# A change to a kernel

A Trainium2 kernel in raw Bass. Each change is traced through the code before it is run; then its result is given, and at the end why.

## The inputs

From the reference program:

~~~python
kernel_name = 'mk_flamingo_gated_d2_seqx_r4_58bd3a'
~~~

The reference program's inputs, by name, type and shape:

~~~text
x: float32 [8, 100, 512]
ctx_2048: float32 [8, 361, 512]
g_xattn: float32 [2]
g_ffn: float32 [2]
L0_xattn_wq: float32 [512, 2048]
L0_xattn_wk: float32 [512, 512]
L0_xattn_wv: float32 [512, 512]
L0_xattn_wo: float32 [2048, 512]
L0_xattn_wk_ctx: float32 [512, 512]
L0_xattn_wv_ctx: float32 [512, 512]
L0_xattn_q_norm_w: float32 [128]
L0_xattn_k_norm_w: float32 [128]
L0_ffn_w_fc: float32 [1280, 512]
L0_ffn_w_proj: float32 [512, 1280]
L1_xattn_Wq: float32 [512, 512]
L1_xattn_bq: float32 [512]
L1_xattn_Wkv: float32 [512, 1024]
L1_xattn_bkv: float32 [1024]
L1_xattn_Wp: float32 [512, 512]
L1_xattn_bp: float32 [512]
L1_ffn_gate_w: float32 [16, 512]
L1_ffn_w1: float32 [16, 512, 352]
L1_ffn_w2: float32 [16, 352, 512]
L1_ffn_sw1: float32 [1, 512, 352]
L1_ffn_sw2: float32 [1, 352, 512]
~~~

## The kernel

This version passes the check below. Parts that the changes do not touch are left out, as marked.

~~~python
from contextlib import ExitStack
# ... lines 2 to 7 stand in the diff
AX = mybir.AxisListType.X
NB, T, D = 8, 100, 512
SC = 361
KC = D // 128
CROWS = (128, 128, 105)
NC = len(CROWS)
COFF = (0, 128, 256)
HQ, HKV, HD = 16, 4, 128
REP = HQ // HKV
KEYS0 = SC + T
ROWS0 = CROWS + (T,)
OFF0 = COFF + (SC,)
EPS_LN, EPS_RMS = 1e-5, 1e-6
NEG = -1e30
FH = 1280
FC = FH // 128
HALF = NB // 2
H1, D1 = 16, 32
KEYS1 = NB * SC
MAGIC = 12582912.0
# ... lines 28 to 36 stand in the diff
                            pattern=[[-1, 128]], channel_multiplier=1).then_inc(done_sem, 1)
def layer0_attention(nc, env, x, ctxT, wq, wk, wv, wo, wkc, wvc, qw, kw, cos, sin, gates):
    X, ident, gate = env["X"], env["ident"], env["gate"]
    with ExitStack() as ctx:
        def sb(name, shape, dt=F32):
            return ctx.enter_context(nc.sbuf_tensor("a_" + name, shape, dt))
        def ps(name, shape, dt=F32):
            return ctx.enter_context(nc.psum_tensor("a_" + name, shape, dt))
        def sem(name):
            return ctx.enter_context(nc.semaphore("a_" + name))
        wq_sb = sb("wq", [128, KC, HQ * HD])
        wk_sb, wv_sb = sb("wk", [128, KC, HKV * HD]), sb("wv", [128, KC, HKV * HD])
        wkc_sb, wvc_sb = sb("wkc", [128, KC, HKV * HD]), sb("wvc", [128, KC, HKV * HD])
        wo_sb = sb("wo", [128, HQ, D])
        ctx_sb = sb("ctx", [128, KC, SC])
        xn, xnT = sb("xn", [T, D]), sb("xnT", [128, KC, T])
        stats, mv = sb("stats", [T, 6]), sb("mv", [T, NB, 2])
        std, rstd = sb("std", [T, NB, 1]), sb("rstd", [T, NB, 1])
        eps_ln, eps_rms = sb("eps_ln", [128, 1]), sb("eps_rms", [128, 1])
        cos_sb, sin_sb = sb("cos", [T, HD]), sb("sin", [T, HD])
        qw_sb, kw_sb = sb("qw", [T, HD]), sb("kw", [128, HD])
        qcos, qsin = sb("qcos", [T, HD]), sb("qsin", [T, HD])
        kcos, ksin = sb("kcos", [T, HD]), sb("ksin", [T, HD])
        sq = sb("sq", [128, 2, 512])
        t1, t2 = sb("t1", [T, 512]), sb("t2", [T, 512])
        qr = sb("qr", [T, HQ * HD])
        kr = sb("kr", [128, 4, HKV * HD])
        qss, kss = sb("qss", [T, HQ]), sb("kss", [128, 4 * HKV])
        qsr, ksr = sb("qsr", [T, HQ]), sb("ksr", [128, 4 * HKV])
        qscale, nqscale = sb("qscale", [T, HQ]), sb("nqscale", [T, HQ])
        kscale = sb("kscale", [128, 4 * HKV])
        qT = sb("qT", [128, HQ, T])
        kT = sb("kT", [128, HKV, KEYS0])
        v_sb = sb("v", [128, 4, HKV * HD])
        identb, mask = sb("identb", [T, T], BF16), sb("mask", [T, T], BF16)
        mx, nm = sb("mx", [T, HQ]), sb("nm", [T, HQ])
        den, rden = sb("den", [T, HQ]), sb("rden", [T, HQ])
# ... lines 74 to 80 left out
        pV, pY = ps("pV", [128, 512]), ps("pY", [128, 512])
        x_in, wkc_in, wq_in, wk_in, wv_in, wvc_in, wo_in, small_in = (
            sem(n) for n in ("x_in", "wkc_in", "wq_in", "wk_in", "wv_in", "wvc_in", "wo_in", "small_in"))
        ctx_in = sem("ctx_in")
        const_ready, mask_ready = sem("const_ready"), sem("mask_ready")
        table_ready = sem("table_ready")
        var_ready, std_ready, xn_ready = sem("var_ready"), sem("std_ready"), sem("xn_ready")
        piece_full = sem("piece_full")
        piece_dve = sem("piece_dve")
        piece_act = sem("piece_act")
        turn_full = sem("turn_full")
        turn_free = sem("turn_free")
        sqrt_done, k_scaled = sem("sqrt_done"), sem("k_scaled")
        s_full, nm_ready = sem("s_full"), sem("nm_ready")
        exp_done = sem("exp_done")
        p_ready = sem("p_ready")
        pv_full = sem("pv_full")
        av_done = sem("av_done")
        y_full, y_done = sem("y_full"), sem("y_done")
        gate_ready = sem("gate_ready")
        PIECES, DVEP, ACTP, TURNS = 13, 9, 12, 24
        XT, Q0, KS, K0, VS, V0 = 0, 1, 5, 6, 9, 10
        SLOT = {0: XT, 1: 1, 3: 2, 5: 3, 7: 4, 9: 5, 11: 6, 13: 7, 15: 8}
        block = ctx.enter_context(nc.Block())
        @block.sync
        def _(sp):
            sp.dma_start(X[0:T], x.rearrange("b p d -> p b d")).then_inc(x_in, 16)
            sp.dma_start(ctx_sb[:], ctxT[0]).then_inc(ctx_in, 16)
            for dst, src in ((cos_sb, cos), (sin_sb, sin), (qw_sb, qw.partition_broadcast(T)),
                             (kw_sb, kw.partition_broadcast(128)), (g_sb, gates.partition_broadcast(128))):
                sp.dma_start(dst[:], src).then_inc(small_in, 16)
            for dst, src, done in ((wq_sb, wq, wq_in), (wk_sb, wk, wk_in), (wkc_sb, wkc, wkc_in),
                                   (wv_sb, wv, wv_in), (wvc_sb, wvc, wvc_in), (wo_sb, wo, wo_in)):
                sp.dma_start(dst[:], src.rearrange("(c p) n -> p c n", p=128)).then_inc(done, 16)
            with sp.Fori(1, NB) as b:
                sp.wait_ge(piece_full, PIECES * b)
# ... lines 117 to 123 stand in the diff
            nc.gpsimd.affine_select(out=mask[:], in_=mask[:], compare_op=ALU.is_ge, fill=NEG, base=0,
                                    pattern=[[-1, T]], channel_multiplier=1)
            nc.gpsimd.affine_select(out=identb[:], in_=identb[:], compare_op=ALU.not_equal, fill=1.0, base=0,
                                    pattern=[[-1, T]], channel_multiplier=1).then_inc(mask_ready, 1)
        @block.tensor
        def _(pe):
            def piece(u, j, first=False):
                if j >= 2:
                    before, w = j - 2, u
                else:
                    before, w = PIECES - 1 - j, None if first else u - 1
                    assert (PIECES - 1) % 2 == 0
                    before = {0: 12, 1: 11}[j]
                if w is not None:
                    if before <= K0 + 2:
                        pe.wait_ge(piece_dve, DVEP * w + before + 1)
                    if before >= 1:
                        pe.wait_ge(piece_act, ACTP * w + before)
                out = pR[j % 2]
                if j == XT:
                    pe.wait_ge(xn_ready, u + 1)
                    for c in range(KC):
                        mm = nc.tensor.transpose(out[:, c * T:(c + 1) * T], xn[:, c * 128:(c + 1) * 128],
                                                 ident[0:T, 0:T])
                    mm.then_inc(piece_full, 1)
                    return
                if j <= KS or j == VS:
                    pe.wait_ge(piece_dve, DVEP * u + XT + 1)
                    n, lhs = T, [xnT[:, c, :] for c in range(KC)]
                else:
                    k = j - (K0 if j < VS else V0)
                    pe.wait_ge(ctx_in, 16 * (u + 1))
                    n, lhs = CROWS[k], [ctx_sb[:, c, COFF[k]:COFF[k] + CROWS[k]] for c in range(KC)]
                if j < KS:
                    pe.wait_ge(wq_in, 16)
                    rhs = [wq_sb[:, c, (j - 1) * 512:j * 512] for c in range(KC)]
                else:
                    w_sb, w_in = ((wk_sb, wk_in) if j == KS else (wkc_sb, wkc_in) if j < VS else
                                  (wv_sb, wv_in) if j == VS else (wvc_sb, wvc_in))
                    pe.wait_ge(w_in, 16)
# ... lines 164 to 167 left out
            def turns_and_values(b):
                pe.wait_ge(piece_dve, DVEP * b + KS)
                for g in range(HKV):
                    pe.wait_ge(turn_free, TURNS * b + g + 1)
                    for r in range(REP):
                        h = REP * g + r
                        mm = nc.tensor.transpose(pT[g % 2][:, r * T:(r + 1) * T], qr[:, h * HD:(h + 1) * HD],
                                                 ident[0:T, 0:T])
# ... lines 176 to 179 left out
                for g in range(HKV):
                    pe.wait_ge(turn_free, TURNS * b + 4 + g + 1)
                    for c in range(4):
                        n = ROWS0[c]
                        mm = nc.tensor.transpose(pT[g % 2][:, OFF0[c]:OFF0[c] + n], kr[0:n, c, g * HD:(g + 1) * HD],
                                                 ident[0:n, 0:n])
# ... lines 186 to 193 left out
            def turn_probs(b, h):
                pe.wait_ge(p_ready, HQ * b + h + 1)
                pe.wait_ge(turn_free, TURNS * b + 8 + h + 1)
                for c in range(4):
                    n = ROWS0[c]
                    mm = nc.tensor.transpose(pT[h % 2][0:n, c * T:(c + 1) * T], P[:, h % 3, OFF0[c]:OFF0[c] + n],
                                             ident[0:T, 0:T])
# ... lines 201 to 219 left out
            def batch(b, more):
                turns_and_values(b)
                for i in range(HQ + 5):
                    if i < HQ:
                        scores(b, i)
                    if more and i in SLOT:
# ... lines 226 to 232 left out
            pe.sem_inc(pv_full, 2)
            pe.wait_ge(const_ready, 1)
# ... lines 235 to 241 left out
        def _(act):
# ... lines 243 to 249 left out
            def batch(b, more):
                for g in range(HKV):
                    act.wait_ge(turn_full, TURNS * b + g + 1)
                    nc.scalar.copy(qT[:, REP * g:REP * (g + 1), :],
# ... lines 254 to 257 left out
                for j in range(VS, VS + 4):
# ... lines 259 to 261 left out
                    nc.scalar.copy(v_sb[0:n, c, :], pR[j % 2][0:n, :]).then_inc(piece_act, 1)
                for g in range(HKV):
                    act.wait_ge(turn_full, TURNS * b + 4 + g + 1)
                    nc.scalar.copy(kT[:, g, :], pT[g % 2][:, 0:KEYS0]).then_inc(turn_free, 1)
                for i in range(HQ + 2):
# ... lines 267 to 270 left out
                    if more and SLOT.get(i, XT) != XT:
                        squares(b + 1, SLOT[i])
                    if i >= 2:
# ... lines 274 to 277 left out
                        nc.scalar.copy(PTs[:, h // REP % 2, :, h % REP * T:(h % REP + 1) * T],
                                       pT[h % 2][:, 0:4 * T].rearrange("p (c t) -> p c t", c=4)).then_inc(turn_free, 1)
            act.sem_inc(turn_free, 2)
            act.sem_inc(exp_done, 2)
# ... lines 282 to 291 left out
        def _(dve):
            def normalise(b):
                nc.vector.tensor_scalar(xn[:], X[0:T, b, :], mv[:, b, 0:1], rstd[:, b, :], ALU.subtract, ALU.mult)\
# ... lines 295 to 329 left out
            def batch(b, more):
# ... lines 331 to 343 left out
                if more:
                    normalise(b + 1)
                dve.drain()
                for i in range(HQ + 5):
# ... lines 348 to 360 left out
                    if more and i in SLOT:
# ... lines 362 to 374 left out
            dve.sem_inc(av_done, 1)
            dve.sem_inc(y_done, 1)
# ... lines 377 to 383 left out
            dve.sem_inc(gate_ready, 1)
# ... lines 385 to 395 left out
            dve.sem_inc(var_ready, 1)
# ... lines 397 to 406 left out
def layer0_ffn(nc, env, w_fcT, w_projT):
    X, ident, gate = env["X"], env["ident"], env["gate"]
    N = HALF * T
    with ExitStack() as ctx:
        def sb(name, shape, dt=F32):
            return ctx.enter_context(nc.sbuf_tensor("b_" + name, shape, dt))
        def ps(name, shape, dt=F32):
            return ctx.enter_context(nc.psum_tensor("b_" + name, shape, dt))
        def sem(name):
            return ctx.enter_context(nc.semaphore("b_" + name))
        wf, wp = sb("wf", [128, KC * FH]), sb("wp", [128, FC * D])
        below = sb("below", [128, KC * FH], BF16)
        qf, qp = sb("qf", [128, KC, FH], BF16), sb("qp", [128, FC, D], BF16)
# ... lines 420 to 424 left out
        xn = sb("xn", [T, 2, D])
        xrest = sb("xrest", [128, 2, KC * T])
        xp = sb("xp", [128, 3, KC, NB * T], BF16)
        relu, hid, rest = sb("relu", [128, 2, N]), sb("hid", [128, 2, N]), sb("rest", [128, 2, N])
        hp = sb("hp", [128, 3, FC, N], BF16)
        pX = [ps(f"pX{i}", [128, 512]) for i in range(2)]
        pH = [ps(f"pH{i}", [128, 512]) for i in range(2)]
        pO = [ps(f"pO{i}", [128, 512]) for i in range(2)]
        pM = ps("pM", [128, 512])
        w_in = [sem("wf_in"), sem("wp_in")]
# ... lines 435 to 446 left out
        def _(sp):
            for i, (dst, src) in enumerate(((wf, w_fcT), (wp, w_projT))):
                sp.dma_start(dst[:].rearrange("p (c n) -> p c n", n=src.shape[1]),
                             src.rearrange("(c p) n -> p c n", p=128)).then_inc(w_in[i], 16)
        @block.tensor
        def _(pe):
            for b in range(NB):
# ... lines 454 to 456 left out
                for c in range(KC):
                    mm = nc.tensor.transpose(pX[b % 2][:, c * T:(c + 1) * T], xn[:, b % 2, c * 128:(c + 1) * 128],
                                             ident[0:T, 0:T])
# ... lines 460 to 465 left out
            with pe.Fori(0, 2) as f:
                for m in range(FC):
                    pe.wait_ge(relu_ready, FC * f + m + 1)
                    k = 0
                    for p in range(3):
                        for c in range(KC):
                            mm = nc.tensor.matmul(pH[m % 2][:, 0:N], qf[:, c, m * 128:(m + 1) * 128],
                                                  xp[:, p, c, bass.ts(f, N)], start=(k == 0), stop=(k == 3 * KC - 1))
# ... lines 474 to 477 left out
                for j in range(HALF):
                    pe.wait_ge(o_done, HALF * f + j + 1)
# ... lines 480 to 487 left out
        def _(act):
            act.sem_inc(relu_ready, 2)
            act.wait_ge(var_ready, 1)
            nc.scalar.activation(std[:], mv[:, :, 1:2], ACT.Sqrt, bias=eps[:]).then_inc(std_ready, 1)
            def high(b):
                act.wait_ge(x_full, b + 1)
                nc.scalar.copy(xp[:, 0, :, b * T:(b + 1) * T], pX[b % 2][:, 0:KC * T].rearrange("p (c t) -> p c t", c=KC))\
                    .then_inc(xhi_ready, 1)
            def middle(b):
                act.wait_ge(xrest_ready, b + 1)
                nc.scalar.copy(xp[:, 1, :, b * T:(b + 1) * T], xrest[:, b % 2, :].rearrange("p (c t) -> p c t", c=KC))\
# ... lines 499 to 504 left out
            for i, w in enumerate((wf, wp)):
                act.wait_ge(w_in[i], 16)
# ... lines 507 to 509 left out
            with act.Fori(0, 2) as f:
                for m in range(FC + 2):
                    if m < FC:
                        act.wait_ge(h_full, FC * f + m + 1)
                        act.wait_ge(sq_ready, FC * f + m + 1)
                        nc.scalar.activation(relu[:, m % 2, :], pH[m % 2][:, 0:N], ACT.Relu).then_inc(relu_ready, 1)
                    if 1 <= m <= FC:
                        act.wait_ge(sq_ready, 2 + FC * f + m)
                        nc.scalar.copy(hp[:, 0, m - 1, :], hid[:, (m - 1) % 2, :]).then_inc(hi_ready, 1)
                    if m >= 2:
                        act.wait_ge(rest_ready, 2 + FC * f + m - 1)
                        nc.scalar.copy(hp[:, 1, m - 2, :], rest[:, (m - 2) % 2, :]).then_inc(mid_ready, 1)
        @block.vector
        def _(dve):
            dve.sem_inc(o_done, 2)
# ... lines 525 to 531 left out
            dve.sem_inc(var_ready, 1)
# ... lines 533 to 535 left out
            def normalise(b):
                if b >= 2:
                    dve.wait_ge(x_full, b - 1)
                nc.vector.tensor_scalar(xn[:, b % 2, :], X[0:T, b, :], mv[:, b, 0:1], rstd[:, b, :],
                                        ALU.subtract, ALU.mult).then_inc(xn_ready, 1)
            def rest_of(b):
                dve.wait_ge(xhi_ready, b + 1)
                nc.vector.tensor_tensor(xrest[:, b % 2, :].rearrange("p (c t) -> p c t", c=KC),
                                        pX[b % 2][:, 0:KC * T].rearrange("p (c t) -> p c t", c=KC),
                                        xp[:, 0, :, b * T:(b + 1) * T], ALU.subtract).then_inc(xrest_ready, 1)
            def low(b):
                dve.wait_ge(xmid_ready, b + 1)
                dve.wait_ge(xrest_ready, b + 1)
                nc.vector.tensor_tensor(xp[:, 2, :, b * T:(b + 1) * T], xrest[:, b % 2, :].rearrange("p (c t) -> p c t", c=KC),
                                        xp[:, 1, :, b * T:(b + 1) * T], ALU.subtract).then_inc(xlo_ready, 1)
# ... lines 551 to 560 left out
            nc.vector.tensor_scalar(mean[:], pM[:, 0:2], 1.0 / (FH * D), 1e-5, ALU.mult, ALU.max)
# ... lines 562 to 569 left out
            for i, (w, q) in enumerate(((wf, qf), (wp, qp))):
                dve.wait_ge(w_in[i], 16)
                nc.vector.tensor_scalar(below[:], w[:], nthr[:, i:i + 1], None, ALU.is_lt)
                dve.drain()
                nc.vector.scalar_tensor_tensor(q[:].rearrange("p c n -> p (c n)"), w[:], thr[:, i:i + 1], below[:],
                                               ALU.is_gt, ALU.subtract).then_inc(q_ready, 1)
                dve.drain()
            dve.sem_inc(sq_ready, 2)
            dve.sem_inc(rest_ready, 2)
            dve.sem_inc(lo_ready, 2)
            with dve.Fori(0, 2) as f:
                for m in range(FC + 2):
# ... lines 582 to 586 left out
                    if 1 <= m <= FC:
# ... lines 588 to 590 left out
                        nc.vector.tensor_tensor(rest[:, (m - 1) % 2, :], hid[:, (m - 1) % 2, :], hp[:, 0, m - 1, :],
                                                ALU.subtract).then_inc(rest_ready, 1)
                    if m >= 2:
                        dve.wait_ge(mid_ready, FC * f + m - 1)
                        dve.wait_ge(rest_ready, 2 + FC * f + m - 1)
                        nc.vector.tensor_tensor(hp[:, 2, m - 2, :], rest[:, (m - 2) % 2, :], hp[:, 1, m - 2, :],
                                                ALU.subtract).then_inc(lo_ready, 1)
                for j in range(HALF):
                    dve.wait_ge(o_full, HALF * f + j + 1)
                    nc.vector.scalar_tensor_tensor(X[0:T, HALF * f + j, :], pO[j % 2][0:T, :], scale[0:T, :],
                                                   X[0:T, HALF * f + j, :], ALU.mult, ALU.add).then_inc(o_done, 1)
# ... lines 602 to 609 left out
def layer1_context(nc, env, ctxT, Wkv, bkv):
# ... lines 611 to 613 left out
    with ExitStack() as ctx:
        def sb(name, shape, dt=F32):
            return ctx.enter_context(nc.sbuf_tensor("c_" + name, shape, dt))
        def ps(name, shape, dt=F32):
            return ctx.enter_context(nc.psum_tensor("c_" + name, shape, dt))
        def sem(name):
            return ctx.enter_context(nc.semaphore("c_" + name))
# ... lines 621 to 624 left out
        Vf = sb("Vf", [128, NCH, D])
        bias = sb("bias", [128, 2 * D])
        kb, kq, rest = sb("kb", [128, D]), sb("kq", [128, D]), sb("rest", [128, D])
        absv = sb("absv", [128, D])
        amax, step, inv = sb("amax", [128, H1]), sb("step", [128, H1]), sb("inv", [128, H1])
        k3 = sb("k3", [128, 2, H1, 3 * D1], BF16)
        vmax, vall, vinv = sb("vmax", [128, D]), sb("vall", [128, D]), sb("vinv", [128, D])
# ... lines 632 to 636 left out
        w_in, bias_in, ident_ready = sem("w_in"), sem("bias_in"), sem("ident_ready")
# ... lines 638 to 643 left out
        turned = sem("turned")
# ... lines 645 to 650 left out
        def _(sp):
            sp.dma_start(ctx_sb[0], ctxT[0]).then_inc(ctx_in[0], 16)
            sp.dma_start(wkv, Wkv.rearrange("(c p) n -> p c n", p=128)).then_inc(w_in, 16)
# ... lines 654 to 668 left out
        def _(pe):
            def turn(w, k):
# ... lines 671 to 678 left out
                mm.then_inc(turned, 1)
            pe.sem_inc(turned, 2)
            pe.wait_ge(w_in, 16)
            pe.wait_ge(ident_ready, 1)
            with pe.Fori(0, NB // 2) as w:
                for k in range(BODY):
# ... lines 685 to 689 left out
                    for half, out in ((0, pK[k % 2]), (1, pV[k % 2])):
                        for d in range(KC):
                            mm = nc.tensor.matmul(out[0:n, :], ctx_sb[i][:, d, COFF[c]:COFF[c] + n],
                                                  wkv[:, d, half * D:(half + 1) * D], start=(d == 0), stop=(d == KC - 1))
# ... lines 694 to 698 left out
        def _(act):
            act.sem_inc(copied, 4)
            act.wait_ge(var_ready, 1)
            nc.scalar.activation(std[:], mv[:, :, 1:2], ACT.Sqrt, bias=eps[:]).then_inc(std_ready, 1)
            with act.Fori(0, NB // 2) as w:
                for k in range(BODY + 1):
                    if k < BODY:
                        n = CROWS[k % NC]
                        act.wait_ge(kq_ready, BODY * w + k + 1)
                        act.wait_ge(turned, BODY * w + k + 1)
                        nc.scalar.copy(k3[0:n, k % 2, :, 0:D1], kq[0:n, :].rearrange("p (h d) -> p h d", d=D1))\
# ... lines 710 to 714 left out
                        nc.scalar.copy(k3[0:n, k % 2, :, D1:2 * D1], rest[0:n, :].rearrange("p (h d) -> p h d", d=D1))\
                            .then_inc(mid_ready, 1)
                    if k >= 1:
                        q = k - 1
                        n = CROWS[q % NC]
                        act.wait_ge(turned, 2 + BODY * w + q + 1)
                        at = 2 * SC * w + SC * (q // NC) + COFF[q % NC]
                        for j in range(2):
                            nc.scalar.copy(K3T[:, 8 * j:8 * j + 8, bass.ds(at, n)],
# ... lines 724 to 726 left out
        def _(dve):
            dve.sem_inc(kv_read, 2)
            dve.sem_inc(lo_ready, 1)
# ... lines 730 to 738 left out
            dve.sem_inc(var_ready, 1)
            dve.wait_ge(std_ready, 1)
            nc.vector.reciprocal(rstd[:], std[:])
            with dve.Fori(0, NB // 2) as w:
                for k in range(BODY):
# ... lines 744 to 748 left out
                    nc.vector.tensor_tensor(kb[0:n, :], pK[k % 2][0:n, :], bias[0:n, 0:D], ALU.add)
# ... lines 750 to 759 left out
                    nc.vector.tensor_tensor(Vf[0:n, ch, :], pV[k % 2][0:n, :], bias[0:n, D:2 * D], ALU.add)\
# ... lines 761 to 763 left out
                    nc.vector.tensor_tensor(heads(rest), heads(kq), k3[0:n, k % 2, :, 0:D1], ALU.subtract)\
# ... lines 765 to 769 left out
                    nc.vector.tensor_tensor(k3[0:n, k % 2, :, 2 * D1:3 * D1], heads(rest), k3[0:n, k % 2, :, D1:2 * D1],
                                            ALU.subtract).then_inc(lo_ready, 1)
            dve.drain()
            dve.sem_inc(vmax_ready, 1)
# ... lines 774 to 782 left out
def layer1_attention(nc, env, Wq, bq, Wp, bp):
    X, gate, ident, identb, mv, rstd = (env[k] for k in ("X", "gate", "ident", "identb", "mv", "rstd"))
# ... lines 785 to 793 left out
    with ExitStack() as ctx:
        def sb(name, shape, dt=F32):
            return ctx.enter_context(nc.sbuf_tensor("d_" + name, shape, dt))
        def ps(name, shape, dt=F32):
            return ctx.enter_context(nc.psum_tensor("d_" + name, shape, dt))
        def sem(name):
            return ctx.enter_context(nc.semaphore("d_" + name))
        wq, wp = sb("wq", [128, KC, D]), sb("wp", [128, KC, D])
        bq_sb, bp_sb = sb("bq", [T, D]), sb("bp", [T, D])
        xn, xnT = sb("xn", [T, D]), sb("xnT", [128, KC, T])
        qb = sb("qb", [T, D])
# ... lines 805 to 815 left out
        O, On, OT, y = sb("O", [T, D]), sb("On", [T, D]), sb("OT", [128, KC, T]), sb("y", [T, D])
        pS = [ps(f"pS{s}", [128, 1024]) for s in range(PARTS)]
        pT = [ps(f"pT{i}", [128, 512]) for i in range(2)]
        w_in, bias_in = sem("w_in"), sem("bias_in")
# ... lines 820 to 835 left out
        def extra(i, first, more):
            return (None if first else OUT.get(i)) or (NEXT.get(i) if more else None)
        def order(first, more):
            out = []
            for i in range(LAG, H1 + LAG):
                out += [("t", i - LAG, g) for g in range(PARTS)] + [("v", i - LAG)]
                if extra(i, first, more):
                    out.append(extra(i, first, more))
            return out if more else out + LAST
        def places(names):
            return {name: (n % 2, n // 2) for n, name in enumerate(names)}
        START, PER0, PER = len(FIRST) // 2, len(order(True, True)) // 2, len(order(False, True)) // 2
        assert len(FIRST) % 2 == 0 and len(order(True, True)) % 2 == 0 and len(order(False, True)) % 2 == 0
        def uses(t, first, more):
            return places(order(first, more)), START if first else START + PER0 + PER * (t - 1)
# ... lines 851 to 855 left out
        def _(sp):
            sp.dma_start(wq[:], Wq.rearrange("(c p) n -> p c n", p=128)).then_inc(w_in, 16)
            sp.dma_start(bq_sb[:], bq.partition_broadcast(T)).then_inc(bias_in, 16)
            sp.dma_start(bp_sb[:], bp.partition_broadcast(T)).then_inc(bias_in, 16)
            sp.dma_start(wp[:], Wp.rearrange("(c p) n -> p c n", p=128)).then_inc(w_in, 16)
        @block.tensor
        def _(pe):
# ... lines 863 to 866 left out
            def turn_x(at, base, t):
                bank = take(at, base, "x")
                pe.wait_ge(xn_ready, t + 1)
                for c in range(KC):
                    mm = nc.tensor.transpose(pT[bank][:, c * T:(c + 1) * T], xn[:, c * 128:(c + 1) * 128], ident[0:T, 0:T])
# ... lines 872 to 891 left out
            def turn_O(at, base, t, name="o"):
                pe.wait_ge(O_ready, t + 1)
                bank = take(at, base, name)
                for c in range(KC):
                    mm = nc.tensor.transpose(pT[bank][:, c * T:(c + 1) * T], On[:, c * 128:(c + 1) * 128], ident[0:T, 0:T])
# ... lines 897 to 936 left out
            def tile(t, first, more):
                at, base = uses(t, first, more)
                for i in range(LAG, H1 + LAG):
                    new = (t, i) if i < H1 else (t + 1, i - H1)
                    slot(at, base, t, i - LAG, new if i < H1 or more else None)
                    use = extra(i, first, more)
# ... lines 943 to 952 left out
                if not more:
# ... lines 954 to 956 left out
            pe.wait_ge(w_in, 32)
# ... lines 958 to 971 left out
        def _(act):
            def copy_x(at, base, t):
                bank = full(act, at, base, "x")
                nc.scalar.copy(xnT[:], pT[bank][:, 0:KC * T].rearrange("p (c t) -> p c t", c=KC)).then_inc(t_free[bank], 1)
                act.drain()
                act.sem_inc(xnT_ready, 1)
            def copy_q(at, base, t, j):
                bank = full(act, at, base, ("q3a", "q3b")[j])
                nc.scalar.copy(Q3T[:, 8 * j:8 * j + 8, :],
# ... lines 981 to 983 left out
                act.sem_inc(q_ready, 1)
            def copy_O(at, base, name="o"):
                bank = full(act, at, base, name)
                nc.scalar.copy(OT[:], pT[bank][:, 0:KC * T].rearrange("p (c t) -> p c t", c=KC)).then_inc(t_free[bank], 1)
                act.drain()
                act.sem_inc(OT_ready, 1)
            def exps(t, h, between=None):
                act.wait_ge(nm_ready, H1 * t + h + 1)
                act.wait_ge(rounded, H1 * t + h + 1)
                for s, (key, keys) in enumerate(PIECE):
# ... lines 994 to 998 left out
            def copy_probs(at, base, t, h):
                for g in range(3):
                    bank = full(act, at, base, ("t", h, g))
                    nc.scalar.copy(IT[:, h % 2, G * g:G * (g + 1), :].rearrange("p r t -> p (r t)").bitcast(F32),
                                   pT[bank][:, 0:G * T // 2]).then_inc(t_free[bank], 1)
            def outputs(at, base, t, h, first=True):
# ... lines 1005 to 1007 left out
                nc.scalar.copy(O[:, h * D1:(h + 1) * D1], pT[bank][0:T, 0:D1]).then_inc(t_free[bank], 1)
            def tile(t, first, more):
                at, base = uses(t, first, more)
                for i in range(LAG, H1 + LAG):
                    copy_probs(at, base, t, i - LAG)
                    if i < H1 or more:
# ... lines 1014 to 1017 left out
                    use = extra(i, first, more)
# ... lines 1019 to 1025 left out
                act.sem_inc(o_done, 1)
                if not more:
                    copy_O(at, base, "last_o")
            for s in range(PARTS):
                act.sem_inc(e_done[s], 1)
            for i in range(2):
                act.sem_inc(t_free[i], 1)
# ... lines 1033 to 1043 left out
        def _(dve):
            heads = lambda t_: t_[:].rearrange("p (h d) -> p h d", d=D1)
            def normalise(t):
                nc.vector.tensor_scalar(xn[:], X[0:T, t, :], mv[:, t, 0:1], rstd[:, t, :], ALU.subtract, ALU.mult)\
# ... lines 1048 to 1066 left out
            def maxima(t, h):
                first = PARTS * (h % 2)
                for s, (_, keys) in enumerate(PIECE):
# ... lines 1070 to 1096 left out
            def tile(t, first, more):
                at, base = uses(t, first, more)
                for i in range(LAG, H1 + LAG):
                    if i == H1:
                        nc.vector.tensor_copy(dsum[:, 0:H1 - 1, :], den[:, 0:H1 - 1, :])
                        if more:
# ... lines 1103 to 1105 left out
                    elif more:
# ... lines 1107 to 1111 left out
                    elif more:
# ... lines 1113 to 1115 left out
                    if i == LAG and more:
                        normalise(t + 1)
                    use = extra(i, first, more)
# ... lines 1119 to 1124 left out
                if not more:
                    dve.drain()
                    finish(t)
                    for part in range(3):
                        add_O(at, base, t, part, "last_y")
                dve.drain()
            dve.sem_inc(rounded, 2)
            for i in range(2):
                nc.vector.memset(I[:, i, KEYS1:KEYS1 + PAD], 0.0)
            dve.wait_ge(bias_in, 32)
            dve.drain()
            normalise(0)
            at = places(FIRST)
            for part in range(3):
                take_q(at, 0, part)
            quantise_q()
            dve.drain()
            steps(0)
            maxima(0, 0)
            maxima(0, 1)
            rounds(0, 0)
            tile(0, True, True)
            with dve.Fori(1, NB - 1) as t:
                tile(t, False, True)
            tile(NB - 1, False, False)
def layer1_moe(nc, env, gate_wT, w1, w2):
    X, gate, ident = env["X"], env["gate"], env["ident"]
    N = HALF * T
    GR, GS = 4, 4
    with ExitStack() as ctx:
        def sb(name, shape, dt=F32):
            return ctx.enter_context(nc.sbuf_tensor("e_" + name, shape, dt))
        def ps(name, shape, dt=F32):
            return ctx.enter_context(nc.psum_tensor("e_" + name, shape, dt))
        def sem(name):
            return ctx.enter_context(nc.semaphore("e_" + name))
        NW = 2
        w1_sb = [sb(f"w1{i}", [128, KC, EH]) for i in range(NW)]
# ... lines 1163 to 1170 stand in the diff
        pair = sb("pair", [T, NB * GR, 6])
        gscore = sb("gscore", [T, NB, GR])
        grank, gcmp = sb("grank", [T, NB, GR]), sb("gcmp", [T, NB, GR])
        rank, cmp = sb("rank", [T, NB, NE]), sb("cmp", [T, NB, NE])
        total = sb("total", [T, NB, 1])
        weight = sb("weight", [T, NB, NE + 1])
        pH = [ps(f"pH{i}", [128, 512]) for i in range(3)]
        pO = [ps(f"pO{i}", [128, 512]) for i in range(4)]
        pX = pO[0:2]
        w_in = [sem(f"w_in{i}") for i in range(NW)]
        gw_in = sem("gw_in")
        var_ready, std_ready = sem("var_ready"), sem("std_ready")
        xn_ready, x_full, xT_ready = sem("xn_s"), sem("x_full"), sem("xT_s")
# ... lines 1184 to 1189 stand in the diff
        block = ctx.enter_context(nc.Block())
        NM = len(EROWS)
        HPER, OPER = 2 * NM, NB
        def number(e, i):
            return e if isinstance(e, int) else NW * e + i
        @block.sync
        def _(sp):
            def load(e, i):
                sp.dma_start(w1_sb[i][:], w1[e]).then_inc(w_in[i], 16)
                sp.dma_start(w2_sb[i][:, 0:2, :], w2[e, 0:256, :].rearrange("(c p) n -> p c n", p=128)).then_inc(w_in[i], 16)
                sp.dma_start(w2_sb[i][0:EROWS[2], 2, :], w2[e, 256:EH, :]).then_inc(w_in[i], 16)
            sp.dma_start(gw[:], gate_wT.rearrange("(c p) n -> p c n", p=128)).then_inc(gw_in, 16)
            for i in range(NW):
                load(i, i)
            with sp.Fori(1, NE // NW) as w:
                for i in range(NW):
                    sp.wait_ge(w_used[i], w)
                    load(NW * w + i, i)
            sp.wait_ge(w_used[0], NE // NW)
            load(NE, 0)
        @block.tensor
        def _(pe):
            pe.sem_inc(o_full, OPER)
            for b in range(NB):
                pe.wait_ge(xn_ready, b + 1)
                if b >= 2:
                    pe.wait_ge(xT_ready, b - 1)
                for c in range(KC):
                    mm = nc.tensor.transpose(pX[b % 2][:, c * T:(c + 1) * T], xn[:, b % 2, c * 128:(c + 1) * 128],
                                             ident[0:T, 0:T])
                mm.then_inc(x_full, 1)
            pe.wait_ge(gw_in, 16)
            pe.wait_ge(xT_ready, NB)
            for b in range(NB):
                for c in range(KC):
# ... lines 1225 to 1255 stand in the diff
            expert(NE, 0)
        @block.scalar
        def _(act):
            act.sem_inc(h_ready, 3)
            act.wait_ge(var_ready, 1)
# ... lines 1261 to 1283 stand in the diff
            def op(ins):
                dve.drain()
            nc.vector.memset(eps[:], EPS_LN)
            for b in range(NB):
                nc.vector.bn_stats(stats[:], X[0:T, b, :])
                dve.drain()
                nc.vector.bn_aggr(mv[:, b, :], stats[:])
                dve.drain()
            dve.sem_inc(var_ready, 1)
            dve.wait_ge(std_ready, 1)
            nc.vector.reciprocal(rstd[:], std[:])
            dve.drain()
            for b in range(NB):
                if b >= 2:
# ... lines 1298 to 1303 stand in the diff
            op(nc.vector.tensor_tensor(pair[:, :, 3:5], s4[:, :, 0:2], s4[:, :, 2:4], ALU.add))
            op(nc.vector.tensor_tensor(pair[:, :, 5:6], s4[:, :, 0:1], s4[:, :, 3:4], ALU.add))
            op(nc.vector.tensor_reduce(gscore[:].rearrange("p b g -> p (b g)"), pair[:], AX, ALU.max))
            def rank_of(rank_, cmp_, v, n):
                op(nc.vector.memset(rank_[:], 0.0))
                for j in range(n):
                    if j + 1 < n:
                        nc.vector.tensor_tensor(cmp_[:, :, j + 1:n], v[:, :, j:j + 1].to_broadcast([T, NB, n - j - 1]),
                                                v[:, :, j + 1:n], ALU.is_ge)
                    if j:
                        nc.vector.tensor_tensor(cmp_[:, :, 0:j], v[:, :, j:j + 1].to_broadcast([T, NB, j]),
                                                v[:, :, 0:j], ALU.is_gt)
                    op(nc.vector.memset(cmp_[:, :, j:j + 1], 0.0))
                    op(nc.vector.tensor_tensor(rank_[:], rank_[:], cmp_[:], ALU.add))
            rank_of(grank, gcmp, gscore, GR)
            op(nc.vector.tensor_scalar(grank[:], grank[:], 2.0, None, ALU.is_lt))
            op(nc.vector.tensor_tensor(s4, s4, grank[:].rearrange("p b g -> p (b g)").unsqueeze(2)
                                       .to_broadcast([T, NB * GR, GS]), ALU.mult))
            rank_of(rank, cmp, score, NE)
            op(nc.vector.tensor_scalar(rank[:], rank[:], 2.0, None, ALU.is_lt))
            op(nc.vector.tensor_tensor(score[:], score[:], rank[:], ALU.mult))
            op(nc.vector.tensor_reduce(total[:], score[:], AX, ALU.add))
            op(nc.vector.tensor_scalar(total[:], total[:], 1e-20, None, ALU.add))
            op(nc.vector.reciprocal(total[:], total[:]))
            op(nc.vector.memset(weight[:], 1.0))
# ... lines 1329 to 1346 stand in the diff
        ident = ctx.enter_context(nc.sbuf_tensor("ident", [128, 128], F32))
        gate = ctx.enter_context(nc.sbuf_tensor("gate", [128, 4], F32))
        env = {"X": X, "ident": ident, "gate": gate}
        layer0_attention(nc, env, dram["x"], dram["ctxT"], dram["wq"], dram["wk"], dram["wv"], dram["wo"],
                         dram["wk_ctx"], dram["wv_ctx"], dram["q_norm_w"], dram["k_norm_w"], dram["cos"], dram["sin"],
                         dram["gates"])
        layer0_ffn(nc, env, dram["w_fcT"], dram["w_projT"])
        with ExitStack() as inner:
            def sb(name, shape, dt=F32):
                env[name] = inner.enter_context(nc.sbuf_tensor(name, shape, dt))
            sb("mv", [T, NB, 2])
            sb("rstd", [T, NB, 1])
            sb("identb", [128, 128], BF16)
            sb("vstep", [128, D])
            sb("K3T", [96, H1, KEYS1], BF16)
            sb("scratch", [128, KC * (1024 + 2 * SC)])
            env["V"] = env["scratch"][:, 0:NB * NC * D // 2].bitcast(BF16).rearrange("p (c n) -> p c n", n=D)
            layer1_context(nc, env, dram["ctxT"], dram["Wkv"], dram["bkv"])
            layer1_attention(nc, env, dram["Wq"], dram["bq"], dram["Wp"], dram["bp"])
        layer1_moe(nc, env, dram["gate_wT"], dram["w1"], dram["w2"])
        store_out(nc, env, out)
def store_out(nc, env, out):
    X = env["X"]
    with ExitStack() as ctx:
        stored = ctx.enter_context(nc.semaphore("stored"))
        block = ctx.enter_context(nc.Block())
        @block.sync
        def _(sp):
            sp.dma_start(out.rearrange("b p d -> p b d"), X[0:T]).then_inc(stored, 16)
            sp.wait_ge(stored, 16)
def rope_tables():
    import numpy as np
    inv = (1.0 / np.float32(10000.0) ** (np.arange(0, HD, 2, dtype=np.float32) / np.float32(HD))).astype(np.float32)
    f = np.outer(np.arange(T, dtype=np.float32), inv).astype(np.float32)
    cos, sin = np.cos(f).astype(np.float32), np.sin(f).astype(np.float32)
    return np.concatenate([cos, cos], 1), np.concatenate([-sin, sin], 1)
def kernel(**inputs):
# ... lines 1384 to 1389 left out
    data = {
# ... lines 1391 to 1401 left out
        "w1": _np.concatenate([a["L1_ffn_w1"], a["L1_ffn_sw1"]]).reshape(NE + 1, KC, 128, EH).transpose(0, 2, 1, 3),
# ... lines 1403 to 1411 left out
    out = nc.dram_tensor("out_0", (NB, T, D), F32, kind="ExternalOutput").ap()
# ... lines 1413 to 1415 left out
~~~

## The check

Each version is built for the chip and then run in the instruction-level simulator with its race detector on. The run must end, and the outputs must be finite and agree with the reference within bounds. A version can fail by a data race, a semaphore race, a deadlock, NaN or inf, wrong values, a read of memory that it has not written, or a refusal by the build. The simulator fills memory that was never written with NaN and refuses most reads of bytes that still belong to an earlier tile. The race detector takes semaphore waits and drains, with what follows from them, as order. Queue order serves between TensorE's matmuls and transposes, except in the row-tile case below; on another engine it does not order a compute instruction's write after an earlier compute instruction's read, whatever the distance. It also counts as data races, when nothing orders them, two engines on one PSUM bank and 32-partition quadrant, reads included; two matmuls from different row tiles of one tiling mode into one bank and quadrant; and two Pool instructions in which different Q7 cores both read or both write the same 16 partitions, the cores being counted from each operand's start partition. A wait on an engine's compute instruction covers its earlier compute instructions. Most reads of SBUF or PSUM bytes last written under another tensor's name are refused, padding included.

## Change 1, to the kernel above

~~~diff
--- before.py
+++ after.py
@@ -2,6 +2,7 @@
 import concourse.bass as bass
 from concourse import mybir
 F32 = mybir.dt.float32
+F32R = mybir.dt.float32r
 BF16 = mybir.dt.bfloat16
 ALU = mybir.AluOpType
 ACT = mybir.ActivationFunctionType
@@ -28,9 +29,7 @@
 NE, EH = 16, 352
 EROWS = (128, 128, 96)
 assert sum(CROWS) == SC and sum(EROWS) == EH
-def rows(ap, n):
-    return ap[0:n]
-def make_identity(pool, nc, tile, zero_sem, done_sem):
+def make_identity(pool, nc, tile, done_sem):
     nc.gpsimd.memset(tile[:], 0.0)
     pool.drain()
     nc.gpsimd.affine_select(out=tile[:], in_=tile[:], compare_op=ALU.not_equal, fill=1.0, base=0,
@@ -117,7 +116,7 @@
                 sp.dma_start(ctx_sb[:], ctxT[b]).then_inc(ctx_in, 16)
         @block.gpsimd
         def _(pool):
-            make_identity(pool, nc, ident, None, const_ready)
+            make_identity(pool, nc, ident, const_ready)
             nc.gpsimd.memset(mask[:], 0.0)
             nc.gpsimd.memset(identb[:], 0.0)
             pool.drain()
@@ -1163,8 +1162,12 @@
         w2_sb = [sb(f"w2{i}", [128, len(EROWS), D]) for i in range(NW)]
         gw = sb("gw", [128, KC, NE])
         xn = sb("xn", [T, 2, D])
+        w1_hl = [sb(f"w1_hl{i}", [128, 2, KC, EH], F32R) for i in range(NW)]
+        w2_hl = [sb(f"w2_hl{i}", [128, 2, len(EROWS), D], F32R) for i in range(NW)]
         xT = sb("xT", [128, KC, NB * T])
+        xT_hl = sb("xT_hl", [128, 2, KC, NB * T], F32R)
         hT = sb("hT", [128, 2, len(EROWS), N])
+        hT_hl = sb("hT_hl", [128, 2, 2, len(EROWS), N], F32R)
         stats, mv, eps = sb("stats", [T, 6]), sb("mv", [T, NB, 2]), sb("eps", [T, 1])
         std, rstd = sb("std", [T, NB, 1]), sb("rstd", [T, NB, 1])
         score = sb("score", [T, NB, NE])
@@ -1184,6 +1187,10 @@
         logits_full, score_ready = sem("logits_full"), sem("score_s")
         h_full = sem("h_full")
         h_ready = sem("h_ready")
+        h_split = sem("h_split")
+        xT_split = sem("xT_split")
+        w1_hi, w2_hi = sem("w1_hi"), sem("w2_hi")
+        w1_split, w2_split = sem("w1_split"), sem("w2_split")
         o_full = sem("o_full")
         o_done = sem("o_done")
         w_used = [sem(f"w_used{i}") for i in range(NW)]
@@ -1225,31 +1232,35 @@
                     mm = nc.tensor.matmul(pX[0][0:T, b * NE:(b + 1) * NE], xT[:, c, b * T:(b + 1) * T], gw[:, c, :],
                                           start=(c == 0), stop=(c == KC - 1))
             mm.then_inc(logits_full, 1)
+            PASSES = ((0, 0), (0, 1), (1, 0))
             def hidden_half(e, i, half):
                 if half == 0:
-                    pe.wait_ge(w_in[i], 48 * (e // NW + 1) if isinstance(e, int) else 48 * (e + 1))
+                    pe.wait_ge(w1_split, number(e, i) + 1)
                 for m in range(NM):
                     k = NM * half + m
                     pe.wait_ge(h_ready, HPER * number(e, i) + k + 1)
-                    for c in range(KC):
-                        mm = nc.tensor.matmul(pH[m][0:EROWS[m], 0:N], w1_sb[i][:, c, m * 128:m * 128 + EROWS[m]],
-                                              xT[:, c, half * N:(half + 1) * N], start=(c == 0), stop=(c == KC - 1))
+                    for n, (c, (w_, x_)) in enumerate((c, p) for c in range(KC) for p in PASSES):
+                        mm = nc.tensor.matmul(pH[m][0:EROWS[m], 0:N], w1_hl[i][:, w_, c, m * 128:m * 128 + EROWS[m]],
+                                              xT_hl[:, x_, c, half * N:(half + 1) * N], start=(n == 0), stop=(n == 3 * KC - 1))
                     mm.then_inc(h_full, 1)
             def output_half(e, i, half):
-                pe.wait_ge(h_ready, 3 + HPER * number(e, i) + NM * (half + 1))
+                pe.wait_ge(h_split, 6 + HPER * number(e, i) + NM * (half + 1))
+                if half == 0:
+                    pe.wait_ge(w2_split, number(e, i) + 1)
                 for j in range(HALF):
                     k = HALF * half + j
                     pe.wait_ge(o_done, OPER * number(e, i) + k + 1)
                     bank = pO[k % 4]
-                    for m in range(NM):
-                        mm = nc.tensor.matmul(bank[0:T, :], hT[0:EROWS[m], half, m, j * T:(j + 1) * T],
-                                              w2_sb[i][0:EROWS[m], m, :], start=(m == 0), stop=(m == NM - 1))
+                    for n, (m, (h_, w_)) in enumerate((m, p) for m in range(NM) for p in PASSES):
+                        mm = nc.tensor.matmul(bank[0:T, :], hT_hl[0:EROWS[m], h_, half, m, j * T:(j + 1) * T],
+                                              w2_hl[i][0:EROWS[m], w_, m, :], start=(n == 0), stop=(n == 3 * NM - 1))
                     mm.then_inc(o_full, 1)
             def expert(e, i):
                 hidden_half(e, i, 0)
                 hidden_half(e, i, 1)
                 output_half(e, i, 0)
                 output_half(e, i, 1)
+            pe.wait_ge(xT_split, NB)
             with pe.Fori(0, NE // NW) as w:
                 for i in range(NW):
                     expert(w, i)
@@ -1261,23 +1272,35 @@
             nc.scalar.activation(std[:], mv[:, :, 1:2], ACT.Sqrt, bias=eps[:]).then_inc(std_ready, 1)
             for b in range(NB):
                 act.wait_ge(x_full, b + 1)
-                nc.scalar.copy(xT[:, :, b * T:(b + 1) * T], pX[b % 2][:, 0:KC * T].rearrange("p (c t) -> p c t", c=KC))\
-                    .then_inc(xT_ready, 1)
+                turned = pX[b % 2][:, 0:KC * T].rearrange("p (c t) -> p c t", c=KC)
+                nc.scalar.copy(xT[:, :, b * T:(b + 1) * T], turned)
+                nc.scalar.copy(xT_hl[:, 0, :, b * T:(b + 1) * T], turned).then_inc(xT_ready, 1)
             act.wait_ge(logits_full, 1)
             nc.scalar.activation(score[:], pX[0][0:T, 0:NB * NE].rearrange("p (b e) -> p b e", e=NE), ACT.Sigmoid)\
                 .then_inc(score_ready, 1)
-            def expert(e, i):
+            def weights_hi(e, i):
+                act.wait_ge(w_in[i], 48 * (e // NW + 1) if isinstance(e, int) else 48 * (e + 1))
+                nc.scalar.copy(w1_hl[i][:, 0], w1_sb[i][:]).then_inc(w1_hi, 1)
+                nc.scalar.copy(w2_hl[i][:, 0, 0:2, :], w2_sb[i][:, 0:2, :])
+                nc.scalar.copy(w2_hl[i][0:EROWS[2], 0, 2, :], w2_sb[i][0:EROWS[2], 2, :]).then_inc(w2_hi, 1)
+            def expert(e, i, after=None):
                 at = number(e, i)
                 for half in range(2):
                     for m in range(NM):
                         act.wait_ge(h_full, HPER * at + NM * half + m + 1)
+                        act.wait_ge(h_split, HPER * at + NM * half + m + 1)
                         if m == 0:
                             act.wait_ge(o_full, OPER * at + HALF * half + HALF)
-                        nc.scalar.activation(hT[0:EROWS[m], half, m, :], pH[m][0:EROWS[m], 0:N], ACT.Silu)\
+                        n = EROWS[m]
+                        nc.scalar.activation(hT[0:n, half, m, :], pH[m][0:n, 0:N], ACT.Silu)
+                        nc.scalar.activation(hT_hl[0:n, 0, half, m, :], pH[m][0:n, 0:N], ACT.Silu)\
                             .then_inc(h_ready, 1)
+                if after:
+                    weights_hi(*after)
+            weights_hi(0, 0)
             with act.Fori(0, NE // NW) as w:
                 for i in range(NW):
-                    expert(w, i)
+                    expert(w, i, (w + i, 1 - i))
             expert(NE, 0)
         @block.vector
         def _(dve):
@@ -1298,6 +1321,11 @@
                     dve.wait_ge(x_full, b - 1)
                 nc.vector.tensor_scalar(xn[:, b % 2, :], X[0:T, b, :], mv[:, b, 0:1], rstd[:, b, :],
                                         ALU.subtract, ALU.mult).then_inc(xn_ready, 1)
+            for b in range(NB):
+                dve.wait_ge(xT_ready, b + 1)
+                cols = slice(b * T, (b + 1) * T)
+                nc.vector.tensor_tensor(xT_hl[:, 1, :, cols], xT[:, :, cols], xT_hl[:, 0, :, cols], ALU.subtract)\
+                    .then_inc(xT_split, 1)
             dve.wait_ge(score_ready, 1)
             s4 = score[:].rearrange("p b (g k) -> p (b g) k", k=GS)
             op(nc.vector.tensor_tensor(pair[:, :, 0:3], s4[:, :, 0:3], s4[:, :, 1:4], ALU.add))
@@ -1329,18 +1357,40 @@
             op(nc.vector.tensor_tensor(weight[:, :, 0:NE], score[:], total[:].to_broadcast([T, NB, NE]), ALU.mult))
             op(nc.vector.tensor_scalar(weight[:], weight[:], gate[0:T, 3:4], None, ALU.mult))
             dve.sem_inc(o_done, 4)
-            def expert(e, i):
+            def split_w1(at, i):
+                dve.wait_ge(w1_hi, at + 1)
+                nc.vector.tensor_tensor(w1_hl[i][:, 1], w1_sb[i][:], w1_hl[i][:, 0], ALU.subtract).then_inc(w1_split, 1)
+            def split_w2(at, i):
+                dve.wait_ge(w2_hi, at + 1)
+                nc.vector.tensor_tensor(w2_hl[i][:, 1, 0:2, :], w2_sb[i][:, 0:2, :], w2_hl[i][:, 0, 0:2, :], ALU.subtract)
+                n = EROWS[2]
+                nc.vector.tensor_tensor(w2_hl[i][0:n, 1, 2, :], w2_sb[i][0:n, 2, :], w2_hl[i][0:n, 0, 2, :], ALU.subtract)\
+                    .then_inc(w2_split, 1)
+                dve.drain()
+                dve.sem_inc(w_used[i], 1)
+            def expert(e, i, more=True):
                 at = number(e, i)
+                for half in range(2):
+                    for m in range(NM):
+                        dve.wait_ge(h_ready, 3 + HPER * at + NM * half + m + 1)
+                        n = EROWS[m]
+                        nc.vector.tensor_tensor(hT_hl[0:n, 1, half, m, :], hT[0:n, half, m, :],
+                                                hT_hl[0:n, 0, half, m, :], ALU.subtract).then_inc(h_split, 1)
+                if more:
+                    split_w1(at + 1, 1 - i)
                 for k in range(NB):
+                    if more and k == HALF:
+                        split_w2(at + 1, 1 - i)
                     dve.wait_ge(o_full, OPER + OPER * at + k + 1)
                     nc.vector.scalar_tensor_tensor(X[0:T, k, :], pO[k % 4][0:T, :], weight[:, k, bass.ds(at, 1)],
                                                    X[0:T, k, :], ALU.mult, ALU.add).then_inc(o_done, 1)
                 dve.drain()
-                dve.sem_inc(w_used[i], 1)
+            split_w1(0, 0)
+            split_w2(0, 0)
             with dve.Fori(0, NE // NW) as w:
                 for i in range(NW):
                     expert(w, i)
-            expert(NE, 0)
+            expert(NE, 0, more=False)
 def build(nc, dram, out, stop="E"):
     with ExitStack() as ctx:
         X = ctx.enter_context(nc.sbuf_tensor("X", [128, NB, D], F32))
~~~

### Trace

1. The diff, hunk by hunk.
 - Line 2: adds the alias `F32R`.
 - Lines 28 and 117: drop `rows` and the unused `zero_sem` argument. The one printed call now passes `const_ready` as `done_sem`.
 - Line 1163: new SBUF tensors `w1_hl`, `w2_hl`, `xT_hl`, `hT_hl`.
 - Line 1184: new semaphores `h_split`, `xT_split`, `w1_hi`, `w2_hi`, `w1_split`, `w2_split`.
 - Line 1225: the PE runs three passes per product and waits on the split semaphores.
 - Line 1261: ACT writes `xT` and `xT_hl[:, 0]`, adds `weights_hi`, writes `hT` and `hT_hl[.., 0]`, and waits on `h_split`.
 - Line 1298: DVE writes `xT_hl[:, 1]`.
 - Line 1329: DVE adds `split_w1`, `split_w2` and the `h_split` loop, and `w_used` moves into `split_w2`.

2. `make_identity(pool, nc, ident, const_ready)` matches the new signature. Its `affine_select` is followed by `.then_inc(done_sem, 1)`. The old body never used the removed argument in any printed line, so this closes.

3. Space, bytes per partition.
 - `w1_sb` takes 11264, `w2_sb` 12288, `gw` 256, `xn` 4096.
 - `w1_hl` takes 2·2·4·352·4 = 22528, and `w2_hl` 2·2·3·512·4 = 24576.
 - `xT` takes 12800, `xT_hl` 25600, `hT` 9600, `hT_hl` 2·2·3·400·4 = 19200.
 - `X` takes 16384 and `ident` 512.
 - These add to about 159 thousand, plus a few thousand of small tensors. The Trainium skill's SBUF page gives about 208 KiB usable, so there is ample room. PSUM is unchanged at three `pH` and four `pO` banks.

4. Operand legality. ACT reads PSUM or SBUF and writes F32R tensors in SBUF. DVE subtracts SBUF tensors that all start at partition 0. The matmuls have both operands F32R, output widths 400 and 512 (one bank), and contraction rows 128 or `EROWS[m]` (96 last). The Trainium skill states no further shape rule for float32r matmuls that these break. The tail rows 96..127 of chunk 2 are never read, because every access slices `0:EROWS[2]`.

5. Does `xT_hl` reach the PE written? ACT's second copy carries `xT_ready`, and a wait on it also covers the first copy. DVE waits `xT_ready >= b + 1` and then increments `xT_split`. The PE waits `xT_split >= NB` = 8 before the experts. The `pX` banks are reused only after `xT_ready >= b - 1`, which now fires after both reads. Ordered.

6. Weights.
 - `weights_hi(0, 0)` waits `w_in[0] >= 48`, which three DMAs of 16 meet.
 - It writes both high parts. `split_w1(0, 0)` waits `w1_hi >= 1`, and `split_w2(0, 0)` waits `w2_hi >= 1`.
 - After a drain, `w_used[0]` becomes 1. Sync then loads expert 2 into slot 0, whose raw weights ACT and DVE have both read by then.
 - For later calls, `(w + i, 1 - i)` gives expert 2w+1 in slot 1 after i = 0 and expert 2w+2 in slot 0 after i = 1. On the last trip, w = 7, i = 1 gives expert 16 in slot 0 with wait 48·9, matching nine loads there.
 - The numbering closes.

7. The hidden products at expert 0. `act.sem_inc(h_ready, 3)` makes the first three PE waits, `h_ready >= 1, 2, 3`, pass. The PE fills `pH[0]`, `pH[1]`, `pH[2]` and brings `h_full` to 3. For k = 3 it waits `h_ready >= 4`, which needs ACT's first activation to complete.

8. ACT at expert 0, half 0, m = 0 waits on three things.
 - `h_full >= 1` is met.
 - `act.wait_ge(h_split, HPER * at + NM * half + m + 1)` becomes `h_split >= 1`.
 - `o_full >= 4` is met by `pe.sem_inc(o_full, OPER)`, which supplies 8.
 What raises `h_split` to 1?

9. The increments of `h_split`. The only printed one is `.then_inc(h_split, 1)` on DVE's low-part subtraction inside `expert`. That instruction follows `dve.wait_ge(h_ready, 3 + HPER * at + NM * half + m + 1)`, which is `h_ready >= 4` at first. `h_ready` stands at 3 until ACT's activation into `hT_hl`, and that activation sits behind ACT's wait for `h_split >= 1`.

10. Is there a priming increment elsewhere? The PE's `h_split` wait, `6 + HPER * number(e, i) + NM * (half + 1)`, includes an offset of 6. ACT's wait has none, so the numbering presumes a start of 6, one for each of the 2·NM hidden buffers. The start of each engine was checked:
 - PE: `pe.sem_inc(o_full, OPER)`.
 - ACT: `act.sem_inc(h_ready, 3)`.
 - DVE: `dve.sem_inc(var_ready, 1)`, then `dve.sem_inc(o_done, 4)`, directly followed by `def split_w1`.
 - Sync increments only DMA semaphores.
 The hunks at 1225, 1261, 1298 and 1329 together with the printed lines show the whole of `layer1_moe`. No line in it adds 6 to `h_split`, and the semaphore is local to that function.

11. The rest state follows.
 - DVE finishes the routing, `split_w1(0, 0)` and `split_w2(0, 0)`, and then stands at `h_ready >= 4` with `h_ready` = 3.
 - ACT stands at `h_split >= 1` with `h_split` = 0.
 - PE stands at `h_ready >= 4`.
 - Sync loads expert 2 into slot 0 and then stands at `w_used[1] >= 1`, since DVE never reaches the `split_w2` for slot 1.
 Nobody can move.

12. Could another failure come first? Until that point the new accesses are those of steps 5 and 6, all ordered. DVE's writes to `weight` are separated by `op` drains. The `pH` banks are written once, and ACT does not read them. The last ACT read of `pX[0]` (the sigmoid) is not followed by any PE write to that bank, because `output_half` is never reached. No NaN arises, since the low parts come from written data.

13. Weighing. The circular wait between ACT's `h_split >= 1` and DVE's `h_ready >= 4` is independent of schedule, because it rests on counts alone. Space and races close before it. The forecast is a hang at the first expert's first activation.

Verdict before the run: it deadlocks (chance of passing: 3 in 100).

### Result

The version deadlocked.

~~~text
DeadlockException: Deadlock detected!
simulate(): machine quiescent with 30 timeline(s) still parked — deadlock:
  core 0 I-10066: parked on SemWait { wait: SyncWait { sync_type: semaphore, id: 96, ant_name: Some("barrier_Pool_Activation_PE_DVE_SP_gather"), wait_mode: sem_ge_imm, wait_value: Some(4), wait_reg: None }, receive_overhead_ns: 8 }
  core 0 I-10193: parked on SemWait { wait: SyncWait { sync_type: semaphore, id: 217, ant_name: Some("e_w_used1"), wait_mode: sem_ge_reg, wait_value: None, wait_reg: Some("SP_SP___fori_8681_i_snap_8684") }, receive_overhead_ns: 0 }
  core 0 I-10201: parked on SemWait { wait: SyncWait { sync_type: semaphore, id: 208, ant_name: Some("e_h_split"), wait_mode: sem_ge_reg, wait_value: None, wait_reg: Some("Activation_tmp_9419") }, receive_overhead_ns: 4 }
  core 0 I-8864: parked on SemWait { wait: SyncWait { sync_type: semaphore, id: 207, ant_name: Some("e_h_ready"), wait_mode: sem_ge_reg, wait_value: None, wait_reg: Some("PE_tmp_8861") }, receive_overhead_ns: 29 }
[cut]
~~~

## Trying a fix

Step 10 names it. The parked `e_h_split` wait on `Activation_tmp_9419` is ACT's wait for 1, and the one on `e_h_ready` is PE's. `h_split` lacks its start of 6; DVE, its only producer, should supply it beside `o_done`. The message is cut.

~~~diff
--- before.py
+++ after.py
@@ -1358,4 +1358,5 @@
             op(nc.vector.tensor_scalar(weight[:], weight[:], gate[0:T, 3:4], None, ALU.mult))
             dve.sem_inc(o_done, 4)
+            dve.sem_inc(h_split, 6)
             def split_w1(at, i):
                 dve.wait_ge(w1_hi, at + 1)
~~~

With 6 at the start, ACT's `HPER * at + NM * half + m + 1` passes through expert 0 and afterwards asks for the previous expert's subtraction from the same buffer. PE's offset of 6 then counts finished splits. The counts of `h_ready`, `o_full`, `w1_hi`, `w2_hi` and `w_used` close over 17 experts, and no space is added. What remains is anything first exercised now: the F32R products' accuracy or a race in the loops. Both look unlikely. Chance of passing: 88 in 100.

The patched version passed the check.

The patched version passed, so the run confirms that the six initial credits close the cycle and that this check finds no second fault behind it; it was not run on a chip. The patch cures the fault and gives up nothing: all three passes, the split tensors and every wait of the change stay, and only an initial count is added. The forecast's two remaining worries, accuracy and a race in the loops, did not show in this check.

## Why change 1 failed

The rule comes from the code: the first use of a buffer has no earlier release to wait for, so its wait must be met by an initial credit or a threshold already reached, or be skipped, as `if b >= 2:` does for `xn`. Here the threshold starts at 1 and the wait is never skipped, so a credit is needed. The six credits match the six half-by-chunk buffers of `hT`. Before the change PE was the only reader of `hT`, and ACT's wait on `o_full`, primed by `pe.sem_inc(o_full, OPER)`, guarded its reuse. After the change DVE is the reader of `hT`, PE and DVE both read the high part in `hT_hl`, and ACT's new wait on DVE's subtractions was left unprimed.

A chip would hang too (not run): the Trainium skill's page on debugging hangs lists unsatisfiable semaphore waits as a cause.

The trace in hindsight. The forecast of a deadlock was right, and steps 8 to 10 decided it. Step 11's parked waits for ACT and SP are on semaphores that the message names, and so is PE's; their values are held in registers and not printed, and DVE's wait is not in the printed part. The recount of step 3 gives 159104 bytes for the listed tensors, and step 6's ninth load into slot 0 holds. The result settles that the build accepted the kernel. The patched version, which keeps the new tensors and the float32r operands, settles steps 3 and 4 for this check only.

To carry over. When a change adds a wait for a reused buffer to be released, find what lets the first use of each buffer through: an initial increment, a threshold that is already met, or a skipped wait. Where it is an increment, check that it covers every use that comes before the first real release can be made, and that the other waits on the same semaphore count it in their offsets.
